# A change to a kernel

A Trainium2 kernel in raw Bass. Each change is traced through the code before it is run; then its result is given, and at the end why.

## The inputs

From the reference program:

~~~python
kernel_name = 'mk_adj_ffn_d1_adj_256_28a5c7'
~~~

The reference program's inputs, by name, type and shape:

~~~text
x: float32 [128, 128, 256]
adj: float32 [128, 128, 128]
L0_gnn_epsilon: float32 []
L0_gnn_W1: float32 [256, 1024]
L0_gnn_b1: float32 [1024]
L0_gnn_rms_weight: float32 [1024]
L0_gnn_W2: float32 [1024, 256]
L0_gnn_b2: float32 [256]
L0_ffn_router_w: float32 [8, 256]
L0_ffn_w1: float32 [8, 256, 256]
L0_ffn_b1: float32 [8, 256]
L0_ffn_w2: float32 [8, 256, 256]
L0_ffn_b2: float32 [8, 256]
~~~

## The kernel

This version passes the check below. Parts that the changes do not touch are left out, as marked.

~~~python
from contextlib import ExitStack
import concourse.bass as bass
from concourse import mybir
F32 = mybir.dt.float32
F32R = mybir.dt.float32r
U32 = mybir.dt.uint32
I32 = mybir.dt.int32
ALU = mybir.AluOpType
ACT = mybir.ActivationFunctionType
AX_X = mybir.AxisListType.X
P = 128
LN_EPS = 1e-5
RMS_EPS = 1e-6
MASKED = -3.0e38
CHUNK_GROUPS = (6, 6, 6, 6, 6, 2)
BS = 256
SCATTER_GROUPS = 3
TAIL_BLOCKS = 8
TAIL_COMBINE = 2
class Plan:
    def __init__(self, NG, NE, GB):
        self.NG = NG
# ... lines 23 to 74 left out
    def row_of(self, n):
        _, _, n0, nb = self.chunks[self.chunk_of[n]]
        k = n - n0
        even = (nb + 1 - n0 % 2) // 2
        if n % 2 == 0:
            return n0 + (k // 2 if n0 % 2 == 0 else (k - 1) // 2)
        return n0 + even + (k // 2 if n0 % 2 else (k - 1) // 2)
    def halves(self, c):
        _, _, n0, nb = self.chunks[c]
        return (nb + 1 - n0 % 2) // 2
    def at(self, table, it):
        return table.get(it, [])
    def late_out(self, it):
        before = self.at(self.run, it - 1)
        return before[-1] if before and it <= self.NG else None
    def turned_first(self, it):
        return [m for m in self.at(self.run, it)
                if m < 2 or self.avail[self.chunk_of[m]] > self.it_of[m - 2]]
    def turned_after(self, n):
        m = n + 2
        return m if m < self.blocks and self.avail[self.chunk_of[m]] <= self.it_of[n] else None
    def turned_in(self, m):
        return self.it_of[m] if m in self.turned_first(self.it_of[m]) else self.it_of[m - 2]
    def rows_first(self, it):
        return [m for m in range(self.blocks) if self.avail[self.chunk_of[m]] == it
                and (m < 2 or self.turned_in(m - 2) < it)]
    def rows_after(self, m):
        k = m + 2
        return k if k < self.blocks and self.avail[self.chunk_of[k]] <= self.turned_in(m) else None
    def first_weights(self, it):
        return [m for m in range(self.blocks) if self.avail[self.chunk_of[m]] == it
                and (m < 2 or self.it_of[m - 2] < it)]
    def first_weights_after(self, n):
        k = n + 2
        return k if k < self.blocks and self.avail[self.chunk_of[k]] <= self.it_of[n] else None
    def out_in(self, n):
        it = self.it_of[n]
        if self.at(self.run, it)[-1] == n:
            if it < self.NG:
                return it + 1
            return self.it_of[n + 1] if n + 1 < self.blocks else it
        return it
    def second_weights(self, it):
        return [m for m in range(self.blocks) if self.avail[self.chunk_of[m]] == it
                and (m < 2 or self.out_in(m - 2) < it)]
    def second_weights_after(self, n):
        k = n + 2
        return k if k < self.blocks and self.avail[self.chunk_of[k]] <= self.out_in(n) else None
    def outs_after(self, n):
        it = self.it_of[n]
        o = []
        if n > 0 and self.out_in(n - 1) == it and self.late_out(it) != n - 1:
            o.append(n - 1)
        if n == self.blocks - 1:
            o.append(n)
        return o
def gnn_moe_kernel(nc, x, adj, eps, W1, b1, rms_w, W2, b2, router_w, w1, eb1, w2, eb2, out):
    NB, N, D = x.shape
    H = W1.shape[1]
    NE = router_w.shape[0]
    GB = 4
    T = GB * N
    NG = NB // GB
    KC = D // P
    NJ = H // P
    NA = 3
    BT = BS // P
    assert (N, D, T, KC, BT) == (P, 256, 512, 2, 2)
    plan = Plan(NG, NE, GB)
    NBLK, NTM, NBM = plan.blocks, plan.nt_max, plan.nb_max
    ROWS_MAX = NBM * BS
    EXPERT_MAX = -(-NTM * P // BS)
    xs_dram = [nc.dram_tensor(f"xs{i}", [ROWS_MAX, D], F32, kind="Internal").ap() for i in range(2)]
    ys_dram = [nc.dram_tensor(f"ys{i}", [ROWS_MAX, D], F32, kind="Internal").ap() for i in range(2)]
    x2_dram = nc.dram_tensor("x2d", [NG, P, GB * D], F32, kind="Internal").ap()
    xn2_dram = nc.dram_tensor("xn2d", [NG, P, GB * D], F32, kind="Internal").ap()
    w1_dram = nc.dram_tensor("w1d", [NE, P, 2 * KC * D], F32, kind="Internal").ap()
    w2_dram = nc.dram_tensor("w2d", [NE, P, 2 * KC * D], F32, kind="Internal").ap()
    b2_dram = nc.dram_tensor("b2d", [NE, P, D], F32, kind="Internal").ap()
    with ExitStack() as ctx:
        def sb(name, shape, dt=F32):
            return ctx.enter_context(nc.sbuf_tensor(name, shape, dt))
# ... lines 157 to 161 left out
        before = sb("before", [P, P], F32R)
# ... lines 163 to 171 left out
        ROWS = 2 * NJ + 2 * KC * NE
# ... lines 173 to 176 left out
        wr = cols[:, 2 * NJ + KC * NE:ROWS].rearrange("p (k e) -> p k e", k=KC)
        b2_row = sb("b2_row", [P, D])
        c2_col = sb("c2_col", [P, KC])
        s0_col = sb("s0_col", [P, 1])
        bb = sb("bb", [P, NJ + 1])
        x_in = sb("x_in", [P, 3, GB, D])
        adj_in = sb("adj_in", [P, 2, GB, N])
        xn = sb("xn", [P, GB, D])
        quad = xn[:, :, :].rearrange("p b d -> p (b d)").rearrange("p (k t) -> p k t", k=KC)
        xn_hi, xn_lo = sb("xn_hi", [P, GB, D], F32R), sb("xn_lo", [P, GB, D], F32R)
        adjT_hi, adjT_lo = sb("adjT_hi", [P, GB, N], F32R), sb("adjT_lo", [P, GB, N], F32R)
        agg = sb("agg", [P, KC, T])
        agg_hi, agg_lo = sb("agg_hi", [P, KC, T], F32R), sb("agg_lo", [P, KC, T], F32R)
        y = sb("y", [P, NA, T])
        act_hi, act_lo = sb("act_hi", [P, NA, T], F32R), sb("act_lo", [P, NA, T], F32R)
        rb = sb("rb", [P, T])
        diag = sb("diag", [P, GB, N])
        x2 = sb("x2", [P, GB, D])
        xn2 = sb("xn2", [P, GB, D])
        xT = sb("xT", [P, KC, T])
# ... lines 197 to 208 left out
        bT_hi, bT_lo = sb("bT_hi", [P, 2, KC, BS], F32R), sb("bT_lo", [P, 2, KC, BS], F32R)
        gelu = sb("gelu", [P, KC, BS])
        gelu_hi, gelu_lo = sb("gelu_hi", [P, 2, KC, BS], F32R), sb("gelu_lo", [P, 2, KC, BS], F32R)
# ... lines 212 to 230 left out
        both = sb("both", [P, NE, NTM], F32R)
# ... lines 232 to 249 left out
        def bank(name):
            return ctx.enter_context(nc.psum_tensor(name, [P, 512], F32))
        A = [bank("A0"), bank("A1")]
        O = [bank("O0"), bank("O1")]
        X = [bank("X0"), bank("X1")]
        F = [bank("F0"), bank("F1")]
        S = {}
        def sem(name):
            S[name] = ctx.enter_context(nc.semaphore("s_" + name))
        for name in ["xl0", "xl1", "xl2", "adj0", "adj1", "small", "W1", "W2", "eb2", "eb_out", "ew0", "ew1", "ew_out0", "ew_out1", "zero",
                     "res_out", "norm_out", "stg0", "stg1", "stg2", "sc0", "sc1", "sc2", "rows0", "rows1",
                     "w1_0", "w1_1", "w2_0", "w2_1", "b2_0", "b2_1", "b2_row", "ys0", "ys1", "res0", "res1",
                     "yg0", "yg1", "yg2", "yg3", "out0", "out1"]:
            sem(name)
        for name in ["const", "turn", "setup", "hid", "prj", "adjT", "xT", "logit", "agg", "V", "ss", "rms", "rank",
                     "bH", "bY", "bT"]:
            sem(name)
        for name in ["rb", "adj_hi", "silu", "act_hi", "xn_hi", "xT_sb", "agg_sb", "gelu", "gelu_hi", "bT_hi", "tanh",
                     "W_hi", "W1T_a"]:
            sem(name)
        for name in ["ones", "cols", "gram", "W_lo", "W1T_v", "epsI", "diag", "x2", "st1", "ag1", "ve1", "st2n", "ag2", "ve2", "updown", "res",
                     "xn", "xn2", "y", "act_lo", "adj_lo", "xn_lo", "agg_hi", "agg_lo", "P", "ms1", "ms2",
                     "lg", "ra", "rc", "gelu_lo", "bT_lo", "yb", "part", "part2", "sum"]:
            sem(name)
        for name in ["pow1", "pow2", "powr", "xb", "eps"]:
            sem(name)
        CONST = 9 + 2 * len(chunk_tiles)
        RA, RA_GAP = 13, 11
        RC, RC_SLOT = 31, 20
        SMALL = 16 * 6
        def J(g, j):
            return g * NJ + j + 1
        def K(g, c):
            return g * KC + c + 1
        def uses(k, ring):
            return k // ring + 1
        def scattered(c):
            last = plan.chunks[c][0] + plan.chunks[c][1]
            return [16 * 2 * GB * len([g for g in range(last) if g % 3 == s]) for s in range(3)]
        def block_rows(dram, n):
            c = plan.chunk_of[n]
            k = plan.row_of(n) - plan.chunks[c][2]
            return dram[c % 2][k * BS:(k + 1) * BS, :].rearrange("(t p) d -> p t d", p=P)
        def burst(it):
            return len(plan.at(plan.run, it)) >= 4
        def out_bank(n):
            it = plan.out_in(n)
            last = plan.at(plan.run, min(it, NG))[-1]
            return (last - n) % 2
# ... lines 299 to 301 left out
            def load_x(g):
                sp.dma_start(x_in[:, g % 3, :, :], x[g * GB:(g + 1) * GB, :, :].rearrange("b n d -> n b d")).then_inc(S[f"xl{g % 3}"], 16)
            def load_adj(g):
                sp.dma_start(adj_in[:, g % 2, :, :], adj[g * GB:(g + 1) * GB, :, :].rearrange("b n m -> n b m")).then_inc(S[f"adj{g % 2}"], 16)
            def chunk_rows(n):
                for s, v in enumerate(scattered(plan.chunk_of[n])):
                    sp.wait_ge(S[f"sc{s}"], v)
            def load_rows(n):
                if n >= 2:
                    sp.wait_ge(S["bT"], n - 1)
                sp.dma_start(xb[:, n % 2, :, :], block_rows(xs_dram, n)).then_inc(S[f"rows{n % 2}"], 16)
            known = {}
            def know(n):
                if n is None or n in known:
                    return
                c = plan.chunk_of[n]
                if n < plan.chunks[c][2] + 2:
                    sp.wait_ge(S["rc"], RC * (c + 1))
                e = sp.value_load(expert_no[0:1, plan.row_of(n):plan.row_of(n) + 1], min_val=0, max_val=NE - 1)
                new = sp.value_load(fresh[0:1, plan.row_of(n):plan.row_of(n) + 1], min_val=0, max_val=1)
                known[n] = e, new
            def load_first(n):
                know(n)
                e, new = known[n]
                if n >= 2:
                    sp.wait_ge(S["bH"], n - 1)
                sp.dma_start(w1_in[:, n % 2, :, :, :].rearrange("p s k f -> p (s k f)").bitcast(F32).unsqueeze(1),
                             w1_dram[bass.ds(e, 1), :, :].rearrange("e p f -> p e f"), cond=new).then_inc(S[f"w1_{n % 2}"], 16)
            def load_second(n):
                know(n)
                e, new = known[n]
                if n >= 2:
                    sp.wait_ge(S["bY"], n - 1)
                sp.dma_start(w2_in[:, n % 2, :, :, :].rearrange("p s k f -> p (s k f)").bitcast(F32).unsqueeze(1),
                             w2_dram[bass.ds(e, 1), :, :].rearrange("e p f -> p e f"), cond=new).then_inc(S[f"w2_{n % 2}"], 16)
            def load_bias(n):
                know(n)
                e, new = known[n]
                if n >= 2:
                    sp.wait_ge(S["yb"], n - 1)
                sp.dma_start(b2_in[:, n % 2, :].unsqueeze(1),
                             b2_dram[bass.ds(e, 1), :, :].rearrange("e p f -> p e f"), cond=new).then_inc(S[f"b2_{n % 2}"], 16)
            def store_block(n):
                c = plan.chunk_of[n]
                if c >= 2 and n == plan.chunks[c][2]:
                    g_end = plan.chunks[c - 2][0] + plan.chunks[c - 2][1]
                    sp.wait_ge(S["sum"], g_end * GB)
                sp.wait_ge(S["yb"], n + 1)
                sp.dma_start(block_rows(ys_dram, n), yb[:, n % 2, :, :]).then_inc(S[f"ys{n % 2}"], 16)
                m = plan.second_weights_after(n)
                if m is not None:
                    load_bias(m)
            def after_out(n):
                m = plan.second_weights_after(n)
                if m is not None:
                    load_second(m)
            def after_turn(n):
                m = plan.rows_after(n)
                if m is not None:
                    load_rows(m)
# ... lines 362 to 371 left out
            def load_expert(e):
                sp.dma_start(ew_stage[:, e % 2, 0, :].rearrange("p (k f) -> p k f", k=KC),
                             w1[e].rearrange("(k p) f -> p k f", p=P)).then_inc(S[f"ew{e % 2}"], 16)
                sp.dma_start(ew_stage[:, e % 2, 1, :].rearrange("p (k f) -> p k f", k=KC),
                             w2[e].rearrange("(k p) f -> p k f", p=P)).then_inc(S[f"ew{e % 2}"], 16)
            def store_expert(e):
                sp.wait_ge(S["part"], 2 * e + 1)
                sp.dma_start(w1_dram[e], w1_in[:, e % 2, :, :, :].rearrange("p s k f -> p (s k f)").bitcast(F32)).then_inc(S[f"ew_out{e % 2}"], 16)
                sp.wait_ge(S["part"], 2 * e + 2)
                sp.dma_start(w2_dram[e], w2_in[:, e % 2, :, :, :].rearrange("p s k f -> p (s k f)").bitcast(F32)).then_inc(S[f"ew_out{e % 2}"], 16)
# ... lines 382 to 462 left out
        def _(pool):
# ... lines 464 to 479 left out
            def add_eps(g):
                if g < 2:
                    pool.wait_ge(S["epsI"], 1)
                pool.wait_ge(S[f"adj{g % 2}"], 16 * uses(g, 2))
                pool.tensor_tensor(adj_in[:, g % 2, :, :], adj_in[:, g % 2, :, :],
                                   eps_ident[:, :].unsqueeze(1).broadcast_to([P, GB, N]), ALU.add).then_inc(S["eps"], 1)
# ... lines 486 to 514 left out
            def body(it):
# ... lines 516 to 533 left out
                if n < NG:
                    pool.wait_ge(S["ms2"], n + 1)
                    pool.tensor_tensor(rrms[:, :], ms[:, 1, :], neg_half[:, :], ALU.pow).then_inc(S["powr"], 1)
                if burst(it):
# ... lines 538 to 543 left out
            def scatter_halves(it):
                return [(g, ts) for g in plan.at(plan.scatter, it) for ts in ((0, 1), (2, 3))]
            def power_of_sums(q):
                pool.wait_ge(S["ve2"], q + 1)
                pool.tensor_tensor(rstd[:, 1, :], var_eps[:, 1, :], neg_half[:, :], ALU.pow).then_inc(S["pow2"], 1)
            def power_of_rows(n):
                pool.wait_ge(S["ve1"], n + 1)
                pool.tensor_tensor(rstd[:, 0, :], var_eps[:, 0, :], neg_half[:, :], ALU.pow).then_inc(S["pow1"], 1)
# ... lines 552 to 556 left out
        def _(act):
            act.dma_start(eps_col[:, :], eps.partition_broadcast(P)).then_inc(S["small"], 16)
            act.dma_start(rows[0:NJ], b1.rearrange("(j p) -> j p", p=P)).then_inc(S["small"], 16)
            act.dma_start(rows[NJ:2 * NJ], rms_w.rearrange("(j p) -> j p", p=P)).then_inc(S["small"], 16)
            r0 = 2 * NJ
            act.dma_start(rows[r0:r0 + KC * NE], eb1.rearrange("e (k p) -> (e k) p", p=P)).then_inc(S["small"], 16)
# ... lines 563 to 565 left out
            def turn_high(m):
                act.wait_ge(S["bT"], m + 1)
                act.activation(bT_hi[:, m % 2, :, :].rearrange("p k s -> p (k s)"), F[0][:, :], ACT.Copy).then_inc(S["bT_hi"], 1)
            def split_W(n):
                src, dst = ((W1_stage, W1_hi), (W2_stage, W2_hi))[n]
                act.wait_ge(S[("W1", "W2")[n]], 16)
                act.activation(dst[:, :, :], src, ACT.Copy).then_inc(S["W_hi"], 1)
            def split_expert(e):
                act.wait_ge(S[f"ew{e % 2}"], 32 * (e // 2 + 1))
                if e >= 2:
                    act.wait_ge(S[f"ew_out{e % 2}"], 32 * (e // 2))
                for w, dst in enumerate((w1_in, w2_in)):
                    act.activation(dst[:, e % 2, 0, :, :].rearrange("p k f -> p (k f)"), ew_stage[:, e % 2, w, :], ACT.Copy).then_inc(S["W_hi"], 1)
            def copy_rms(g):
                act.wait_ge(S["rms"], g + 1)
                if g >= 1:
                    act.wait_ge(S["y"], J(g - 1, NJ - 1))
                act.activation(rb[:, :], X[1][:, :], ACT.Copy).then_inc(S["rb"], 1)
            def body(it):
                g, q, n = it, it - 1, it + 1
                gnn, nxt, prv = 0 <= it < NG, n < NG, 0 <= q < NG
                def silu(j):
                    act.wait_ge(S["y"], J(g, j))
                    act.activation(y[:, J(g, j) % NA, :], y[:, J(g, j) % NA, :], ACT.Silu, scale=rms_w_col[:, j:j + 1]).then_inc(S["silu"], 1)
                def high(j):
                    act.wait_ge(S["silu"], J(g, j))
                    if J(g, j) > NA:
                        act.wait_ge(S["prj"], J(g, j) - NA)
                    act.activation(act_hi[:, J(g, j) % NA, :], y[:, J(g, j) % NA, :], ACT.Copy).then_inc(S["act_hi"], 1)
                def copy_agg(c):
                    act.wait_ge(S["agg"], K(n, c))
                    act.activation(agg[:, c, :], X[c][:, :], ACT.Copy).then_inc(S["agg_sb"], 1)
                def copy_xT(c):
                    act.wait_ge(S["xT"], K(q, c))
                    if q >= 1:
                        act.wait_ge(S["logit"], q)
                    act.activation(xT[:, c, :], X[1 - c][:, :], ACT.Copy).then_inc(S["xT_sb"], 1)
                if gnn and not burst(g - 1):
                    copy_rms(g)
                if gnn:
                    silu(0)
                    high(0)
                if nxt:
                    act.wait_ge(S["adjT"], n + 1)
                    if n >= 1:
                        act.wait_ge(S["agg"], K(n - 1, KC - 1))
                    act.activation(adjT_hi[:, :, :].rearrange("p b n -> p (b n)"), X[0][:, :], ACT.Copy).then_inc(S["adj_hi"], 1)
                if gnn:
                    silu(1)
                    high(1)
                if prv:
                    copy_xT(0)
                if gnn:
                    silu(2)
                    high(2)
                if nxt:
                    act.wait_ge(S["xn"], GB * (n + 1))
                    if n >= 1:
                        act.wait_ge(S["agg"], K(n - 1, KC - 1))
                    act.activation(xn_hi[:, :, :], xn[:, :, :], ACT.Copy).then_inc(S["xn_hi"], 1)
                if gnn:
                    silu(3)
                    high(3)
                if prv:
                    copy_xT(1)
                if gnn:
                    silu(4)
                    high(4)
                    silu(5)
# ... lines 635 to 648 left out
                for k, m in enumerate(plan.at(plan.run, it)):
                    for f in range(KC):
# ... lines 651 to 655 left out
                        act.activation(gelu[:, f, :], F[1][:, f * BS:(f + 1) * BS], ACT.Gelu,
                                       bias=b1_of[:, f, plan.row_of(m):plan.row_of(m) + 1]).then_inc(S["gelu"], 1)
                    act.wait_ge(S["gelu"], 2 * m + 2)
                    if m >= 2:
                        act.wait_ge(S["bY"], m - 1)
                    act.activation(gelu_hi[:, m % 2, :, :], gelu[:, :, :], ACT.Copy).then_inc(S["gelu_hi"], 1)
                    t = plan.turned_after(m)
                    if t is not None:
# ... lines 664 to 667 left out
                if c is not None:
                    nt = plan.chunks[c][1] * GB
                    act.wait_ge(S["ra"], RA * c + RA_GAP)
                    act.activation(half_tanh[:, 0:nt], gap[:, 0:nt], ACT.Tanh, scale=0.5).then_inc(S["tanh"], 1)
            body_first = -1
            split_W(0)
            act.wait_ge(S["turn"], 3)
            for k in range(2):
                act.activation(W1T[:, 2 * k:2 * k + 2, :].rearrange("p j d -> p (j d)"), A[k][:, :], ACT.Copy).then_inc(S["W1T_a"], 1)
            body(body_first)
            split_W(1)
# ... lines 679 to 681 left out
        def _(dve):
# ... lines 683 to 688 left out
            def turn_low(m):
                dve.wait_ge(S["bT_hi"], m + 1)
                dve.tensor_tensor(bT_lo[:, m % 2, :, :].rearrange("p k s -> p (k s)"), F[0][:, :],
                                  bT_hi[:, m % 2, :, :].rearrange("p k s -> p (k s)").bitcast(F32), ALU.subtract).then_inc(S["bT_lo"], 1)
            def block_out(n, src):
                dve.wait_ge(S["bY"], n + 1)
                dve.wait_ge(S[f"b2_{n % 2}"], 16 * uses(n, 2))
                if n >= 2:
                    dve.wait_ge(S[f"ys{n % 2}"], 16 * (n // 2))
                dve.tensor_tensor(yb[:, n % 2, :, :], src[:, :].rearrange("p (t d) -> p t d", t=BT),
                                  b2_in[:, n % 2, :].unsqueeze(1).broadcast_to([P, BT, D]), ALU.add).then_inc(S["yb"], 1)
            def split_low(e):
                for w, dst in enumerate((w1_in, w2_in)):
                    dve.wait_ge(S["W_hi"], 2 + 2 * e + w + 1)
                    dve.tensor_tensor(dst[:, e % 2, 1, :, :].rearrange("p k f -> p (k f)"), ew_stage[:, e % 2, w, :],
                                      dst[:, e % 2, 0, :, :].rearrange("p k f -> p (k f)").bitcast(F32), ALU.subtract).then_inc(S["part"], 1)
            def combine(u):
                g, b = u // GB, u % GB
                if b == 0:
                    dve.wait_ge(S[f"res{g % 2}"], 16 * uses(g, 2))
                dve.wait_ge(S[f"yg{u % 4}"], 32 * uses(u, 4))
                dve.scalar_tensor_tensor(out=res[:, g % 2, b, :], in0=yg[:, u % 4, 0, :], scalar=weight[:, 0, u:u + 1],
                                         in1=res[:, g % 2, b, :], op0=ALU.mult, op1=ALU.add).then_inc(S["part2"], 1)
                dve.wait_ge(S["part2"], u + 1)
                dve.scalar_tensor_tensor(out=res[:, g % 2, b, :], in0=yg[:, u % 4, 1, :], scalar=weight[:, 1, u:u + 1],
                                         in1=res[:, g % 2, b, :], op0=ALU.mult, op1=ALU.add).then_inc(S["sum"], 1)
# ... lines 715 to 826 left out
            def row_stats(n):
                dve.wait_ge(S[f"xl{n % 3}"], 16 * uses(n, 3))
                for t in range(GB):
                    dve.bn_stats(stats[:, 0, t, :], x_in[:, n % 3, t, :]).then_inc(S["st1"], 1)
                dve.wait_ge(S["st1"], GB * (n + 1))
                for t in range(GB):
                    dve.bn_aggr(mean_var[:, 0, t, :], stats[:, 0, t, :]).then_inc(S["ag1"], 1)
                dve.wait_ge(S["ag1"], GB * (n + 1))
                dve.tensor_scalar(var_eps[:, 0, :], mean_var[:, 0, :, 1], LN_EPS, None, ALU.add).then_inc(S["ve1"], 1)
            def add_residual(q):
                dve.wait_ge(S["prj"], J(q, NJ - 1))
                dve.wait_ge(S["xb"], q + 1)
                if q >= 1:
                    dve.wait_ge(S["res_out"], 16 * q)
                for h in range(2):
                    dve.tensor_tensor(x2[:, 2 * h:2 * h + 2, :].rearrange("p b d -> p (b d)"), O[h][:, :],
                                      x_in[:, q % 3, 2 * h:2 * h + 2, :].rearrange("p b d -> p (b d)"), ALU.add).then_inc(S["x2"], 1)
            def sum_stats(q):
                for t in range(GB):
                    dve.wait_ge(S["x2"], 2 * q + t // 2 + 1)
                    dve.bn_stats(stats[:, 1, t, :], x2[:, t, :]).then_inc(S["st2n"], 1)
                dve.wait_ge(S["st2n"], GB * (q + 1))
                for t in range(GB):
                    dve.bn_aggr(mean_var[:, 1, t, :], stats[:, 1, t, :]).then_inc(S["ag2"], 1)
                dve.wait_ge(S["ag2"], GB * (q + 1))
                dve.tensor_scalar(var_eps[:, 1, :], mean_var[:, 1, :, 1], LN_EPS, None, ALU.add).then_inc(S["ve2"], 1)
            def square_form(n):
                for c in range(KC):
                    dve.wait_ge(S["V"], K(n, c))
                    dve.scalar_tensor_tensor(out=quad[:, c, :], in0=X[c][:, :], scalar=c2_col[:, c:c + 1], in1=agg[:, c, :],
                                             op0=ALU.add, op1=ALU.mult).then_inc(S["P"], 1)
            def mean_squares(n):
                dve.wait_ge(S["ss"], n + 1)
                dve.tensor_scalar(ms[:, 0, :], X[0][:, 0:GB], 1.0 / H, s0_col[:, 0:1], ALU.mult, ALU.add).then_inc(S["ms1"], 1)
                dve.wait_ge(S["ms1"], n + 1)
                if n >= 1:
                    dve.wait_ge(S["powr"], n)
                dve.tensor_scalar(ms[:, 1, :], ms[:, 0, :], 0.0, RMS_EPS, ALU.max, ALU.add).then_inc(S["ms2"], 1)
            def rms_diagonal(n):
                dve.wait_ge(S["powr"], n + 1)
                if n >= 1:
                    dve.wait_ge(S["rms"], n)
                dve.tensor_tensor(diag[:, :, :], ident[:, :].unsqueeze(1).broadcast_to([P, GB, N]),
                                  rrms[:, :].unsqueeze(2).broadcast_to([P, GB, N]), ALU.mult).then_inc(S["diag"], 1)
            def body(it):
# ... lines 872 to 876 left out
                def scaled(j):
                    dve.wait_ge(S["hid"], J(g, j))
                    if j == 0:
                        dve.wait_ge(S["rb"], g + 1)
                    if J(g, j) > NA:
                        dve.wait_ge(S["act_hi"], J(g, j) - NA)
                        dve.wait_ge(S["act_lo"], J(g, j) - NA)
                    dve.scalar_tensor_tensor(out=y[:, J(g, j) % NA, :], in0=A[j % 2][:, :], scalar=b1_col[:, j:j + 1], in1=rb[:, :],
                                             op0=ALU.add, op1=ALU.mult).then_inc(S["y"], 1)
                def low(j):
                    dve.wait_ge(S["act_hi"], J(g, j))
                    dve.tensor_tensor(act_lo[:, J(g, j) % NA, :], y[:, J(g, j) % NA, :], act_hi[:, J(g, j) % NA, :].bitcast(F32),
                                      ALU.subtract).then_inc(S["act_lo"], 1)
                if gnn and not burst(g - 1):
                    rms_diagonal(g)
# ... lines 892 to 894 left out
                    scaled(0)
                if late_n is not None:
                    block_out(late_n, F[1])
                if gnn:
                    scaled(1)
                if prv and not burst(q):
                    sum_stats(q)
                if gnn:
                    low(0)
                if nxt:
                    dve.wait_ge(S["adj_hi"], n + 1)
                    dve.tensor_tensor(adjT_lo[:, :, :].rearrange("p b n -> p (b n)"), X[0][:, :],
                                      adjT_hi[:, :, :].rearrange("p b n -> p (b n)").bitcast(F32), ALU.subtract).then_inc(S["adj_lo"], 1)
                if gnn:
                    scaled(2)
                    low(1)
                if prv:
                    dve.wait_ge(S["pow2"], q + 1)
                    if q >= 1:
                        dve.wait_ge(S["norm_out"], 16 * q)
                        dve.wait_ge(S["xT"], K(q - 1, KC - 1))
                    for t in range(GB):
                        dve.tensor_scalar(xn2[:, t, :], x2[:, t, :], mean_var[:, 1, t, 0:1], rstd[:, 1, t:t + 1],
                                          ALU.subtract, ALU.mult).then_inc(S["xn2"], 1)
                    dve.tensor_scalar(up[:, :], rstd[:, 1, :], 1.0, None, ALU.add).then_inc(S["updown"], 1)
                    dve.scalar_tensor_tensor(out=down[:, :], in0=mean_var[:, 1, :, 0], scalar=-1.0, in1=rstd[:, 1, :],
# ... lines 921 to 924 left out
                if nxt:
# ... lines 926 to 928 left out
                    for t in range(GB):
                        dve.tensor_scalar(xn[:, t, :], x_in[:, n % 3, t, :], mean_var[:, 0, t, 0:1], rstd[:, 0, t:t + 1],
                                          ALU.subtract, ALU.mult).then_inc(S["xn"], 1)
                if gnn:
                    scaled(4)
                    low(3)
                if prv:
                    dve.wait_ge(S["updown"], 2 * (q + 1))
                    dve.wait_ge(S["xn2"], GB * (q + 1))
                    for t in range(GB):
                        dve.tensor_scalar(x2[:, t, :], x2[:, t, :], up[:, t:t + 1], down[:, t:t + 1], ALU.mult, ALU.add).then_inc(S["res"], 1)
                if placed is not None:
                    place_slots(placed, 1)
                    place_slots(placed, 2)
                if nxt:
                    dve.wait_ge(S["xn_hi"], n + 1)
                    dve.tensor_tensor(xn_lo[:, :, :], xn[:, :, :], xn_hi[:, :, :].bitcast(F32), ALU.subtract).then_inc(S["xn_lo"], 1)
                if gnn:
                    scaled(5)
                    low(4)
                if placed is not None:
                    place_slots(placed, 3)
                    place_slots(placed, 4)
                if prv:
                    c = plan.chunk_of_group[q]
                    t0 = (q - plan.chunks[c][0]) * GB
# ... lines 955 to 970 left out
                    for u in units[:2]:
                        combine(u)
                    units = units[2:]
                if routed is not None:
                    route(routed, 2)
                if gnn:
                    low(7)
                if nxt:
                    for c in range(KC):
                        dve.wait_ge(S["agg_sb"], K(n, c))
                        if n >= 1 and c == 0:
                            dve.wait_ge(S["hid"], J(n - 1, NJ - 1))
                            dve.wait_ge(S["V"], 2 * n)
                        dve.tensor_copy(agg_hi[:, c, :], agg[:, c, :]).then_inc(S["agg_hi"], 1)
                        dve.wait_ge(S["agg_hi"], K(n, c))
                        dve.tensor_tensor(agg_lo[:, c, :], agg[:, c, :], agg_hi[:, c, :].bitcast(F32), ALU.subtract).then_inc(S["agg_lo"], 1)
                        if c == 0 and n + 1 < NG:
                            row_stats(n + 1)
                for m in plan.turned_first(it)[:1]:
                    turn_low(m)
                if nxt:
                    square_form(n)
                    if not burst(it):
                        mean_squares(n)
                for m in plan.turned_first(it)[1:]:
# ... lines 996 to 999 left out
                for k, m in enumerate(plan.at(plan.run, it)):
                    dve.wait_ge(S["gelu_hi"], m + 1)
                    if m >= 2:
                        dve.wait_ge(S["bY"], m - 1)
                    dve.tensor_tensor(gelu_lo[:, m % 2, :, :], gelu[:, :, :], gelu_hi[:, m % 2, :, :].bitcast(F32),
                                      ALU.subtract).then_inc(S["gelu_lo"], 1)
                    if k == 1 and nxt and burst(it):
                        mean_squares(n)
# ... lines 1008 to 1029 left out
            def setup_gram():
                dve.wait_ge(S["setup"], 1)
                dve.tensor_copy(gram, X[0][:, 0:3 * P]).then_inc(S["gram"], 1)
                dve.tensor_scalar(c2_col[:, :], X[1][:, 0:KC], 2.0, None, ALU.mult).then_inc(S["gram"], 1)
                dve.tensor_scalar(s0_col[:, :], X[1][:, KC:KC + 1], 1.0 / H, None, ALU.mult).then_inc(S["gram"], 1)
                dve.wait_ge(S["gram"], 1)
                dve.tensor_scalar(gram[:, P:2 * P], gram[:, P:2 * P], 2.0, None, ALU.mult).then_inc(S["gram"], 1)
                dve.wait_ge(S["gram"], 4)
                dve.tensor_copy(G_hi[:, :, :].rearrange("p b d -> p (b d)"), gram).then_inc(S["gram"], 1)
                dve.wait_ge(S["gram"], 5)
                dve.tensor_tensor(G_lo[:, :, :].rearrange("p b d -> p (b d)"), gram,
                                  G_hi[:, :, :].rearrange("p b d -> p (b d)").bitcast(F32), ALU.subtract).then_inc(S["gram"], 1)
            def split_W(n):
                src, hi, lo = ((W1_stage, W1_hi, W1_lo), (W2_stage, W2_hi, W2_lo))[n]
                dve.wait_ge(S["W_hi"], n + 1)
                dve.tensor_tensor(lo[:, :, :], src, hi[:, :, :].bitcast(F32), ALU.subtract).then_inc(S["W_lo"], 1)
            row_stats(0)
            dve.wait_ge(S["turn"], 1)
            dve.tensor_copy(cols[:, :], F[0][:, 0:ROWS]).then_inc(S["cols"], 1)
            dve.wait_ge(S["cols"], 1)
            dve.tensor_tensor(bb[:, 0:NJ], b1_col, b1_col, ALU.mult).then_inc(S["cols"], 1)
            dve.wait_ge(S["cols"], 2)
            dve.tensor_reduce(bb[:, NJ:NJ + 1], bb[:, 0:NJ], AX_X, ALU.add).then_inc(S["cols"], 1)
# ... lines 1053 to 1062 left out
        def _(pe):
            def three(dst, hi, lo, m_hi, m_lo, start, stop):
                pe.matmul(dst, hi, m_hi, start=start, stop=False, skip_group_check=True)
                pe.matmul(dst, hi, m_lo, start=False, stop=False, skip_group_check=True)
                return pe.matmul(dst, lo, m_hi, start=False, stop=stop, skip_group_check=True)
            def turn(m):
                pe.wait_ge(S[f"rows{m % 2}"], 16 * uses(m, 2))
                if m >= 1:
                    pe.wait_ge(S["bT_lo"], m)
                for c in range(KC):
                    for t in range(BT):
                        mm = pe.transpose(F[0][:, c * BS + t * P:c * BS + (t + 1) * P], xb[:, m % 2, t, c * P:(c + 1) * P], ident[:, :])
                mm.then_inc(S["bT"], 1)
            def block_hidden(m):
                pe.wait_ge(S[f"w1_{m % 2}"], 16 * uses(m, 2))
                pe.wait_ge(S["bT_lo"], m + 1)
                if m >= 1:
                    pe.wait_ge(S["gelu"], 2 * m)
                    it = plan.it_of[m]
                    if plan.late_out(it) == m - 1:
                        pe.wait_ge(S["yb"], m)
                for f in range(KC):
                    fs = slice(f * P, (f + 1) * P)
                    for c in range(KC):
                        mm = three(F[1][:, f * BS:(f + 1) * BS], w1_in[:, m % 2, 0, c, fs], w1_in[:, m % 2, 1, c, fs],
                                   bT_hi[:, m % 2, c, :], bT_lo[:, m % 2, c, :], c == 0, c == KC - 1)
                mm.then_inc(S["bH"], 1)
            def block_out(m, dst, first):
                pe.wait_ge(S[f"w2_{m % 2}"], 16 * uses(m, 2))
                pe.wait_ge(S["gelu_lo"], m + 1)
                if not first and m >= 2:
                    pe.wait_ge(S["yb"], m - 1)
                for t in range(BT):
                    ts = slice(t * P, (t + 1) * P)
                    for f in range(KC):
                        mm = three(dst[:, t * D:(t + 1) * D], gelu_hi[:, m % 2, f, ts], gelu_lo[:, m % 2, f, ts],
                                   w2_in[:, m % 2, 0, f, :], w2_in[:, m % 2, 1, f, :], f == 0, f == KC - 1)
                mm.then_inc(S["bY"], 1)
            def body(it):
                g, q, n = it, it - 1, it + 1
                gnn, nxt, prv = 0 <= it < NG, n < NG, 0 <= q < NG
                late_n = plan.late_out(it)
                def hidden(j):
                    if j == 0:
                        pe.wait_ge(S["agg_lo"], K(g, KC - 1))
                        if g == 0:
                            pe.wait_ge(S["W_lo"], 1)
                    if j >= 2:
                        pe.wait_ge(S["y"], J(g, j - 2))
                    elif g >= 1:
                        pe.wait_ge(S["y"], J(g - 1, NJ - 2 + j))
                        ran = plan.at(plan.run, it - 1)
                        if ran:
                            pe.wait_ge(S["yb"], ran[-1] - 1 + j)
                    js = slice(j * P, (j + 1) * P)
                    for c in range(KC):
                        mm = three(A[j % 2][:, :], W1_hi[:, c, js], W1_lo[:, c, js], agg_hi[:, c, :], agg_lo[:, c, :], c == 0, c == KC - 1)
                    mm.then_inc(S["hid"], 1)
                def project(j):
                    pe.wait_ge(S["act_lo"], J(g, j))
                    if j == 0:
                        if g >= 1:
# ... lines 1125 to 1128 left out
                    for h in range(2):
                        for t in range(2):
                            ts = slice((2 * h + t) * P, (2 * h + t + 1) * P)
                            mm = three(O[h][:, t * D:(t + 1) * D], act_hi[:, a, ts], act_lo[:, a, ts], W2_hi[:, j, :], W2_lo[:, j, :],
                                       j == 0 and t == 0, j == NJ - 1)
                    mm.then_inc(S["prj"], 1)
                def adjacency():
                    pe.wait_ge(S["eps"], n + 1)
                    if n >= 1:
                        pe.wait_ge(S["ms1"], n)
                    for b in range(GB):
                        mm = pe.transpose(X[0][:, b * P:(b + 1) * P], adj_in[:, n % 2, b, :], ident[:, :])
                    mm.then_inc(S["adjT"], 1)
                def aggregate(c):
                    if c == 0:
                        pe.wait_ge(S["xn_lo"], n + 1)
                        pe.wait_ge(S["adj_lo"], n + 1)
                        if prv:
                            pe.wait_ge(S["xT_sb"], K(q, 1))
                    else:
                        if prv:
                            pe.wait_ge(S["lg"], q + 1)
                        elif gnn:
                            pe.wait_ge(S["rb"], g + 1)
                    cs = slice(c * P, (c + 1) * P)
                    for b in range(GB):
                        mm = three(X[c][:, b * N:(b + 1) * N], xn_hi[:, b, cs], xn_lo[:, b, cs], adjT_hi[:, b, :], adjT_lo[:, b, :], True, True)
                    mm.then_inc(S["agg"], 1)
                def gram_rows(c):
                    if c == 0:
                        pe.wait_ge(S["agg_lo"], K(n, KC - 1))
                        three(X[0][:, :], G_hi[:, 0, :], G_lo[:, 0, :], agg_hi[:, 0, :], agg_lo[:, 0, :], True, False)
                        mm = three(X[0][:, :], G_hi[:, 1, :], G_lo[:, 1, :], agg_hi[:, 1, :], agg_lo[:, 1, :], False, True)
                    else:
                        mm = three(X[1][:, :], G_hi[:, 2, :], G_lo[:, 2, :], agg_hi[:, 1, :], agg_lo[:, 1, :], True, True)
                    mm.then_inc(S["V"], 1)
                def sum_squares():
                    pe.wait_ge(S["P"], K(n, KC - 1))
                    for t in range(GB):
                        for c in range(KC):
                            mm = pe.matmul(X[0][:, t:t + 1], quad[:, c, t * P:(t + 1) * P], ones[:, 0:1], start=c == 0, stop=c == KC - 1,
                                           skip_group_check=True)
                    mm.then_inc(S["ss"], 1)
                def tokens(c):
                    if c == 0:
                        pe.wait_ge(S["xn2"], GB * (q + 1))
                        if gnn:
                            pe.wait_ge(S["rb"], g + 1)
                        else:
                            pe.wait_ge(S["P"], K(q, 1))
                    else:
                        if nxt:
                            pe.wait_ge(S["adj_lo"], n + 1)
                        else:
                            pe.wait_ge(S["ms1"], NG)
                    for t in range(GB):
                        mm = pe.transpose(X[1 - c][:, t * P:(t + 1) * P], xn2[:, t, c * P:(c + 1) * P], ident[:, :])
                    mm.then_inc(S["xT"], 1)
                def logits():
                    pe.wait_ge(S["xT_sb"], K(q, 1))
                    for t in range(GB):
                        for c in range(KC):
                            mm = pe.matmul(X[1][:, t * NE:(t + 1) * NE], xT[:, c, t * P:(t + 1) * P], wr[:, c, :], start=c == 0, stop=c == KC - 1,
                                           skip_group_check=True)
                    mm.then_inc(S["logit"], 1)
                def rms_rows(g):
                    pe.wait_ge(S["diag"], g + 1)
                    placed = plan.route.get(g - 1)
                    if placed is not None and not burst(g - 1):
                        pe.wait_ge(S["rc"], RC * placed + 1)
                    pe.matmul(X[1][:, :], ones[:, :], diag[:, :, :].rearrange("p b n -> p (b n)"), start=True, stop=True).then_inc(S["rms"], 1)
                def count(c):
                    nt = plan.chunks[c][1] * GB
                    pe.wait_ge(S["ra"], RA * (c + 1))
                    if nxt:
                        pe.wait_ge(S["P"], K(n, 1))
                        if burst(it):
                            pe.wait_ge(S["rb"], n + 1)
                    if c == 0:
                        pe.wait_ge(S["ones"], 3)
                    pe.matmul(X[1][:, 0:NE * nt], before[:, :], both[:, :, 0:nt], start=True, stop=True, skip_group_check=True)
                    pe.matmul(X[1][:, NE * nt:2 * NE * nt], ones_r[:, :], both[:, :, 0:nt], start=True, stop=True,
                              skip_group_check=True).then_inc(S["rank"], 1)
                if gnn:
                    hidden(0)
# ... lines 1214 to 1305 left out
_INS = ['x', 'adj', 'L0_gnn_epsilon', 'L0_gnn_W1', 'L0_gnn_b1', 'L0_gnn_rms_weight', 'L0_gnn_W2', 'L0_gnn_b2',
        'L0_ffn_router_w', 'L0_ffn_w1', 'L0_ffn_b1', 'L0_ffn_w2', 'L0_ffn_b2']
_OUTS = [((128, 128, 256), 'float32')]
def kernel(**inputs):
# ... lines 1310 to 1315 left out
    for name in _INS:
# ... lines 1317 to 1320 left out
        args.append(nc.dram_tensor(f"in_{name}_dram", a.shape, _mybir.dt.from_np(a.dtype), kind="ExternalInput").ap())
    for i, (shape, dtype) in enumerate(_OUTS):
        dt = _mybir.dt.from_np(_np.dtype(dtype))
        args.append(nc.dram_tensor(f"out_{i}_dram", shape, dt, kind="ExternalOutput").ap())
# ... lines 1325 to 1329 left out
~~~

## The check

Each version is built for the chip and then run in the instruction-level simulator with its race detector on. The run must end, and the outputs must be finite and agree with the reference within bounds. A version can fail by a data race, a semaphore race, a deadlock, NaN or inf, wrong values, a read of memory that it has not written, or a refusal by the build. The simulator fills memory that was never written with NaN and refuses most reads of bytes that still belong to an earlier tile.

## Change 1, to the kernel above

~~~diff
--- before.py
+++ after.py
@@ -183,8 +183,7 @@
         adj_in = sb("adj_in", [P, 2, GB, N])
         xn = sb("xn", [P, GB, D])
         quad = xn[:, :, :].rearrange("p b d -> p (b d)").rearrange("p (k t) -> p k t", k=KC)
-        xn_hi, xn_lo = sb("xn_hi", [P, GB, D], F32R), sb("xn_lo", [P, GB, D], F32R)
-        adjT_hi, adjT_lo = sb("adjT_hi", [P, GB, N], F32R), sb("adjT_lo", [P, GB, N], F32R)
+        adjT = sb("adjT", [P, GB, N])
         agg = sb("agg", [P, KC, T])
         agg_hi, agg_lo = sb("agg_hi", [P, KC, T], F32R), sb("agg_lo", [P, KC, T], F32R)
         y = sb("y", [P, NA, T])
@@ -264,11 +263,11 @@
         for name in ["const", "turn", "setup", "hid", "prj", "adjT", "xT", "logit", "agg", "V", "ss", "rms", "rank",
                      "bH", "bY", "bT"]:
             sem(name)
-        for name in ["rb", "adj_hi", "silu", "act_hi", "xn_hi", "xT_sb", "agg_sb", "gelu", "gelu_hi", "bT_hi", "tanh",
+        for name in ["rb", "adj_sb", "silu", "act_hi", "xT_sb", "agg_hi", "agg_sb", "gelu", "gelu_hi", "bT_hi", "tanh",
                      "W_hi", "W1T_a"]:
             sem(name)
         for name in ["ones", "cols", "gram", "W_lo", "W1T_v", "epsI", "diag", "x2", "st1", "ag1", "ve1", "st2n", "ag2", "ve2", "updown", "res",
-                     "xn", "xn2", "y", "act_lo", "adj_lo", "xn_lo", "agg_hi", "agg_lo", "P", "ms1", "ms2",
+                     "xn", "xn2", "y", "act_lo", "agg_lo", "P", "ms1", "ms2",
                      "lg", "ra", "rc", "gelu_lo", "bT_lo", "yb", "part", "part2", "sum"]:
             sem(name)
         for name in ["pow1", "pow2", "powr", "xb", "eps"]:
@@ -594,6 +593,7 @@
                     act.activation(act_hi[:, J(g, j) % NA, :], y[:, J(g, j) % NA, :], ACT.Copy).then_inc(S["act_hi"], 1)
                 def copy_agg(c):
                     act.wait_ge(S["agg"], K(n, c))
+                    act.activation(agg_hi[:, c, :], X[c][:, :], ACT.Copy).then_inc(S["agg_hi"], 1)
                     act.activation(agg[:, c, :], X[c][:, :], ACT.Copy).then_inc(S["agg_sb"], 1)
                 def copy_xT(c):
                     act.wait_ge(S["xT"], K(q, c))
@@ -609,7 +609,7 @@
                     act.wait_ge(S["adjT"], n + 1)
                     if n >= 1:
                         act.wait_ge(S["agg"], K(n - 1, KC - 1))
-                    act.activation(adjT_hi[:, :, :].rearrange("p b n -> p (b n)"), X[0][:, :], ACT.Copy).then_inc(S["adj_hi"], 1)
+                    act.activation(adjT[:, :, :].rearrange("p b n -> p (b n)"), X[0][:, :], ACT.Copy).then_inc(S["adj_sb"], 1)
                 if gnn:
                     silu(1)
                     high(1)
@@ -618,11 +618,6 @@
                 if gnn:
                     silu(2)
                     high(2)
-                if nxt:
-                    act.wait_ge(S["xn"], GB * (n + 1))
-                    if n >= 1:
-                        act.wait_ge(S["agg"], K(n - 1, KC - 1))
-                    act.activation(xn_hi[:, :, :], xn[:, :, :], ACT.Copy).then_inc(S["xn_hi"], 1)
                 if gnn:
                     silu(3)
                     high(3)
@@ -853,6 +848,7 @@
             def square_form(n):
                 for c in range(KC):
                     dve.wait_ge(S["V"], K(n, c))
+                    dve.wait_ge(S["agg_sb"], K(n, c))
                     dve.scalar_tensor_tensor(out=quad[:, c, :], in0=X[c][:, :], scalar=c2_col[:, c:c + 1], in1=agg[:, c, :],
                                              op0=ALU.add, op1=ALU.mult).then_inc(S["P"], 1)
             def mean_squares(n):
@@ -901,10 +897,6 @@
                     sum_stats(q)
                 if gnn:
                     low(0)
-                if nxt:
-                    dve.wait_ge(S["adj_hi"], n + 1)
-                    dve.tensor_tensor(adjT_lo[:, :, :].rearrange("p b n -> p (b n)"), X[0][:, :],
-                                      adjT_hi[:, :, :].rearrange("p b n -> p (b n)").bitcast(F32), ALU.subtract).then_inc(S["adj_lo"], 1)
                 if gnn:
                     scaled(2)
                     low(1)
@@ -940,9 +932,6 @@
                 if placed is not None:
                     place_slots(placed, 1)
                     place_slots(placed, 2)
-                if nxt:
-                    dve.wait_ge(S["xn_hi"], n + 1)
-                    dve.tensor_tensor(xn_lo[:, :, :], xn[:, :, :], xn_hi[:, :, :].bitcast(F32), ALU.subtract).then_inc(S["xn_lo"], 1)
                 if gnn:
                     scaled(5)
                     low(4)
@@ -977,13 +966,8 @@
                     low(7)
                 if nxt:
                     for c in range(KC):
-                        dve.wait_ge(S["agg_sb"], K(n, c))
-                        if n >= 1 and c == 0:
-                            dve.wait_ge(S["hid"], J(n - 1, NJ - 1))
-                            dve.wait_ge(S["V"], 2 * n)
-                        dve.tensor_copy(agg_hi[:, c, :], agg[:, c, :]).then_inc(S["agg_hi"], 1)
                         dve.wait_ge(S["agg_hi"], K(n, c))
-                        dve.tensor_tensor(agg_lo[:, c, :], agg[:, c, :], agg_hi[:, c, :].bitcast(F32), ALU.subtract).then_inc(S["agg_lo"], 1)
+                        dve.tensor_tensor(agg_lo[:, c, :], X[c][:, :], agg_hi[:, c, :].bitcast(F32), ALU.subtract).then_inc(S["agg_lo"], 1)
                         if c == 0 and n + 1 < NG:
                             row_stats(n + 1)
                 for m in plan.turned_first(it)[:1]:
@@ -1141,8 +1125,8 @@
                     mm.then_inc(S["adjT"], 1)
                 def aggregate(c):
                     if c == 0:
-                        pe.wait_ge(S["xn_lo"], n + 1)
-                        pe.wait_ge(S["adj_lo"], n + 1)
+                        pe.wait_ge(S["xn"], GB * (n + 1))
+                        pe.wait_ge(S["adj_sb"], n + 1)
                         if prv:
                             pe.wait_ge(S["xT_sb"], K(q, 1))
                     else:
@@ -1152,14 +1136,16 @@
                             pe.wait_ge(S["rb"], g + 1)
                     cs = slice(c * P, (c + 1) * P)
                     for b in range(GB):
-                        mm = three(X[c][:, b * N:(b + 1) * N], xn_hi[:, b, cs], xn_lo[:, b, cs], adjT_hi[:, b, :], adjT_lo[:, b, :], True, True)
+                        mm = pe.matmul(X[c][:, b * N:(b + 1) * N], xn[:, b, cs], adjT[:, b, :], start=True, stop=True, skip_group_check=True)
                     mm.then_inc(S["agg"], 1)
                 def gram_rows(c):
                     if c == 0:
                         pe.wait_ge(S["agg_lo"], K(n, KC - 1))
+                        pe.wait_ge(S["agg_sb"], K(n, 0))
                         three(X[0][:, :], G_hi[:, 0, :], G_lo[:, 0, :], agg_hi[:, 0, :], agg_lo[:, 0, :], True, False)
                         mm = three(X[0][:, :], G_hi[:, 1, :], G_lo[:, 1, :], agg_hi[:, 1, :], agg_lo[:, 1, :], False, True)
                     else:
+                        pe.wait_ge(S["agg_sb"], K(n, 1))
                         mm = three(X[1][:, :], G_hi[:, 2, :], G_lo[:, 2, :], agg_hi[:, 1, :], agg_lo[:, 1, :], True, True)
                     mm.then_inc(S["V"], 1)
                 def sum_squares():
@@ -1178,7 +1164,7 @@
                             pe.wait_ge(S["P"], K(q, 1))
                     else:
                         if nxt:
-                            pe.wait_ge(S["adj_lo"], n + 1)
+                            pe.wait_ge(S["adj_sb"], n + 1)
                         else:
                             pe.wait_ge(S["ms1"], NG)
                     for t in range(GB):
~~~

### Trace

1. Hunks in order.
- Allocation: `xn_hi`, `xn_lo`, `adjT_hi`, `adjT_lo` go; `adjT` [128, 4, 128] fp32 comes.
- Semaphores: `adj_hi`, `adj_lo`, `xn_hi`, `xn_lo` go; `adj_sb` comes; `agg_hi` moves to the group of ACT-incremented names.
- ACT `copy_agg`: a first activation X[c] -> `agg_hi`, then X[c] -> `agg`.
- ACT: X[0] -> `adjT`, inc `adj_sb`; the `xn_hi` copy and its two waits go.
- DVE `square_form`: wait on `agg_sb` added.
- DVE: the `adjT_lo` and `xn_lo` blocks go.
- DVE: the `agg_hi` copy goes with waits on `agg_sb`, `hid` and `V`; `agg_lo` now reads X[c].
- PE `aggregate`: waits on `xn` and `adj_sb`; one fp32 matmul per b. `gram_rows`: waits on `agg_sb`. `tokens(1)`: wait on `adj_sb`.

2. Space. Removed: four tensors of 4096, 4096, 2048 and 2048 bytes per partition. Added: 2048. SBUF use falls by 10240 bytes, so space cannot be the problem.

3. Operands. `xn[:, b, cs]` is fp32 [128,128], `adjT[:, b, :]` fp32 [128,128], output 128 fp32 columns in X[c]. Both operands are fp32, as in `sum_squares`, and four outputs fill 2048 bytes, one bank. Each has start=True on disjoint columns, and none accumulates later, so clearing bits over the bank loses nothing. ACT writing `agg_hi` as F32R from PSUM has the form of `turn_high`. DVE `agg_lo` takes X[c] from PSUM and `agg_hi` from SBUF: one PSUM tensor input, which is legal.

4. First write of each new name. `adjT` is written by ACT before `adj_sb` reaches n+1, and PE waits for that before `aggregate(0)`. For it=-1, n=0: `xn` must reach 4 and `adj_sb` 1. Both have writers in the printed bodies: four `xn` increments per n, one `adj_sb` per n.

5. Is `adjT` overwritten while PE reads it? ACT keeps `act.wait_ge(S["agg"], K(n - 1, KC - 1))`: for n=1 that is 2, the last matmul of `aggregate(1)` for n=0; for n=31 it is 62. MATMULs complete in program order, so that count covers both halves.

6. Is `xn` overwritten while PE reads it? `quad` is a view of `xn`. Within one n, `square_form` writes `quad[:, 0]` after `V` >= K(n,0), and `gram_rows(0)` waits for `agg_lo` K(n,1), which follows `agg_hi` K(n,1) and `agg` K(n,1). So both aggregates are complete. Across n, `mean_squares(n-1)` waits on `ss` n, and it sits on DVE before the next body's `xn` writes, in the burst case at k==1. `ss` follows every matmul reading `quad`. The removed xn_hi wait is therefore not needed.

7. Bank X[0] between `adjT` and its next writer. `tokens(1)` overwrites X[0] after `adj_sb` n+1. The only printed reader of the turned adjacency is now the ACT copy, complete at that count. `aggregate(0)` waits on `adj_sb` and, with prv, on `xT_sb` K(q,1). No DVE reader remains.

8. Does `agg_hi` lose protection? The removed DVE waits were `hid` J(n-1, NJ-1) and `V` 2n. ACT now writes it after `agg` K(n,c). `gram_rows(n-1)` precedes `sum_squares(n-1)`, whose `ss` gates DVE's `xn` for n and so `aggregate(n)`: the V part holds. For `hidden(7)` of g=n-1, order holds if it is issued before `aggregate(0)` on PE, or if `copy_agg` stands after `silu(7)` on ACT. Both call sites are left out, so this stays open. `agg_lo` is safer: DVE's `low(7)` comes first, and needs `act_hi` J(g,7), hence `hid` J(g,7).

9. Does overwriting `agg` meet an old reader? DVE `square_form(n-1)` increments `P`, `sum_squares` waits for P K(n-1,1), and `ss` leads to `xn` and `agg` as in step 8. Closed. The new reader in `square_form(n)` waits for `agg_sb` K(n,c).

10. Who touches X[c] after `aggregate(c)`? ACT runs two instructions over the whole bank:
`act.activation(agg_hi[:, c, :], X[c][:, :], ACT.Copy).then_inc(S["agg_hi"], 1)`
`act.activation(agg[:, c, :], X[c][:, :], ACT.Copy).then_inc(S["agg_sb"], 1)`
DVE does `dve.wait_ge(S["agg_hi"], K(n, c))`, then reads X[c][:, :]. The DVE read is ordered behind the first activation only. Is it ordered with the second? Nothing on ACT waits for `agg_lo` between them, and DVE no longer waits on `agg_sb` there.

11. By hand, it=-1, n=0, c=0: `agg`=1 releases ACT; `agg_hi`=1 releases DVE onto X[0] while ACT begins its second read of X[0], all four quadrants, 512 columns. DVE has no gnn or prv work in this trip to hold it back. Same for c=1 on X[1] if DVE is through `row_stats(1)`; the pair recurs through n=31. The page "PSUM — Partial Sum Buffer" says that ScalarE and VectorE on one bank and quadrant collide even when both only read, and that readers mostly get wrong data. In the old code DVE took `agg` from SBUF after `agg_sb`, so this pair did not exist.

12. Overwrite after those reads. `gram_rows(0)` waits for `agg_lo` K(n,1) and `agg_sb` K(n,0); `gram_rows(1)` adds `agg_sb` K(n,1). PE writes thus follow both readers. These waits order PE, not the two readers between themselves.

13. Cycle check. ACT `copy_agg` needs only `agg`; DVE `agg_lo` needs `agg_hi`; PE `gram_rows` needs both. `square_form` waits on `agg_sb`, already demanded by PE before `V`. No printed cycle appears. Counts match: `agg_hi` still gets two per n, from ACT alone.

14. Weighing. The bank conflict of steps 10 and 11 is unordered in the first trip and every later one, earlier than the open question of step 8, which starts at n=1. Values would otherwise stay near the reference, since fp32 replaces the split product. The remaining doubt is whether the check reports two reads of one bank. The forecast is a PSUM bank conflict between the ACT copy into `agg` and the DVE subtraction into `agg_lo`.

Verdict before the run: it fails with a data race (chance of passing: 36 in 100).

### Result

The version failed with a data race.

~~~text
PsumBankConflict: PSUM bank conflict (core 0): DVE READ(X0) and the earlier Activation READ(X0) both use PSUM bank 4, partitions 0-31, and nothing orders them: the earlier instruction is Activation instruction #12 and engine DVE is only synchronized with Activation instructions through #11.
Prior Instruction I-10898 : ACT Activation out=[dt.float32@agg_set:[[1024, 128], [1, 512]]] in=[dt.float32@X0_set:[[512, 128], [1, 512]], 0, 1, 0] func=ActivationFunctionType.Copy  update:S[s_agg_sb]++1
Current Instruction I-14706 : DVE TensorTensor wait:S[s_agg_hi]>=1 out=[dt.float32r@agg_lo_set:[[1024, 128], [1, 512]]] in=[dt.float32@X0_set:[[512, 128], [1, 512]], dt.float32@agg_hi_set:[[1024, 128], [1, 512]]] op=AluOpType.subtract  update:S[s_agg_lo]++1
~~~

## Trying a fix

Step 10 found it: I-10898 updates `s_agg_sb`, while I-14706 waits only for `s_agg_hi` >= 1, hence X0 bank 4 unordered, c=1 likewise. DVE needs the `agg_sb` wait. Step 8's open `agg_hi` overwrite gets its dropped `hid` wait on ACT; that count also follows `V` 2n on PE.

~~~diff
--- before.py
+++ after.py
@@ -594,4 +594,6 @@
                 def copy_agg(c):
                     act.wait_ge(S["agg"], K(n, c))
+                    if n >= 1 and c == 0:
+                        act.wait_ge(S["hid"], J(n - 1, NJ - 1))
                     act.activation(agg_hi[:, c, :], X[c][:, :], ACT.Copy).then_inc(S["agg_hi"], 1)
                     act.activation(agg[:, c, :], X[c][:, :], ACT.Copy).then_inc(S["agg_sb"], 1)
@@ -968,4 +970,5 @@
                     for c in range(KC):
                         dve.wait_ge(S["agg_hi"], K(n, c))
+                        dve.wait_ge(S["agg_sb"], K(n, c))
                         dve.tensor_tensor(agg_lo[:, c, :], X[c][:, :], agg_hi[:, c, :].bitcast(F32), ALU.subtract).then_inc(S["agg_lo"], 1)
                         if c == 0 and n + 1 < NG:
~~~

Both ACT reads of X[c] finish before DVE reads that bank, and PE still waits for `agg_lo` before overwriting it. No space or count changes. The new `hid` wait could deadlock only if `copy_agg(0)` stands before activations that PE needs ahead of `hidden(7)`; that call is left out, but `silu(5)` is printed earlier. A second, hidden fault elsewhere remains possible, though steps 5 to 9 close the other reuse cases. Chance of passing: 84 in 100.

The patched version passed the check.

The pass confirms that `agg_sb` orders the reads of both banks. The patch cures this fault, though DVE's subtraction can no longer start before the copy into `agg` ends. The `hid` wait was not tested alone; it is unproven extra order, resting on left-out call sites. The patched version was not run on a chip.

## Why change 1 failed

Rule, from the message and the Trainium skill's page "PSUM — Partial Sum Buffer": two different engines on one bank and quadrant must be ordered, reads against reads included. Before change 1, DVE waited for `agg_sb` and took `agg` from SBUF, so it never read the bank here.

A chip would be harmed too where the reads overlap: the same page gives status 1004 with mostly wrong data. This kernel on a chip: not run.

The trace in hindsight. The forecast before the first run was right, and steps 10 and 11 decided it. The doubt left in step 14, whether the check reports two reads of one bank, is settled: it does. Step 8 rested on left-out call sites for `hidden(7)` against the ACT write of `agg_hi`. The patched version passes with a `hid` wait before that write, so its pass does not tell whether the order was already there; the left-out call sites would be needed for that.

To carry over. When a change makes a second engine read a PSUM bank directly, list every instruction of the first engine on that bank and the same 32-partition quadrants, reads included, and check that the wait covers the last of them or that a later one waits in return; a semaphore from the first of two back-to-back reads does not cover the second.
